# A change to a kernel

A Trainium2 kernel in raw Bass. Each change is traced through the code before it is run; then its result is given, and at the end why.

## The inputs

From the reference program:

~~~python
kernel_name = 'mk_adj_seq_d4_adj_r2_c84df9'
~~~

The reference program's inputs, by name, type and shape:

~~~text
x: float32 [8, 1024, 256]
adj: float32 [8, 1024, 1024]
L0_gnn_fc_w: float32 [256, 256]
L0_gnn_fc_b: float32 [256]
L0_gnn_q_w: float32 [1, 256]
L0_gnn_q_b: float32 [1]
L0_gnn_k_w: float32 [1, 256]
L0_gnn_k_b: float32 [1]
L1_gnn_Wq: float32 [256, 256]
L1_gnn_bq: float32 [256]
L1_gnn_Wk: float32 [256, 256]
L1_gnn_bk: float32 [256]
L1_gnn_Wc: float32 [256, 256]
L1_gnn_gamma: float32 [256]
L1_gnn_beta: float32 [256]
L2_gnn_Wq: float32 [256, 256]
L2_gnn_bq: float32 [256]
L2_gnn_Wk: float32 [256, 256]
L2_gnn_bk: float32 [256]
L2_gnn_Wv: float32 [256, 256]
L2_gnn_bv: float32 [256]
L2_gnn_Wo: float32 [256, 256]
L2_gnn_bo: float32 [256]
L2_gnn_gamma: float32 [256]
L2_gnn_beta: float32 [256]
L3_gnn_Wq: float32 [256, 256]
L3_gnn_bq: float32 [256]
L3_gnn_Wk: float32 [256, 256]
L3_gnn_bk: float32 [256]
L3_gnn_Wv: float32 [256, 256]
L3_gnn_bv: float32 [256]
L3_gnn_Wo: float32 [256, 256]
L3_gnn_bo: float32 [256]
L3_gnn_g1: float32 [256]
L3_gnn_b1: float32 [256]
L3_gnn_g2: float32 [256]
L3_gnn_b2: float32 [256]
L3_gnn_Wf1: float32 [256, 1024]
L3_gnn_bf1: float32 [1024]
L3_gnn_Wf2: float32 [1024, 256]
L3_gnn_bf2: float32 [256]
~~~

## The kernel

This version passes the check below. Parts that the changes do not touch are left out, as marked.

~~~python
from contextlib import ExitStack
import concourse.bass as bass
from concourse import mybir
F32 = mybir.dt.float32
BF16 = mybir.dt.bfloat16
ACT = mybir.ActivationFunctionType
ALU = mybir.AluOpType
AX = mybir.AxisListType
P = 128
N = 1024
D = 256
T = N // P
C = D // P
HALF = 512
H = 8
DK = D // H
FF = 4 * D
F = FF // P
AUG = 3 * DK + 1
LAG = 3
RING = 4
POOL_TILES = (0, 2, 3, 5, 7)
DVE_TILES = tuple(t for t in range(T) if t not in POOL_TILES)
EARLY_EXPS = (1, 2, 5, 6)
EARLY_MASKS = (3, 4, 6, 7)
EPS = 1e-5
AUG_DMAS = 6
AUG_COUNT = 16 * 2 * AUG_DMAS
LOWEST = -3.0e38
LINEAR = [
    ("y1_t", range(4), "AD"), ("q1", range(4), "AD"), ("v1", range(4), "AD"),
    ("y2_t", range(2), "AD"), ("q2.0", range(1), "D"), ("k2.0", range(1), "D"),
# ... lines 33 to 40 left out
PART_UNITS = [(0, 0, 0), (0, 1, 0), (0, 0, 1), (0, 1, 1), (1, 0, 0), (1, 0, 1), (1, 1, 0), (1, 1, 1)]
UPPER = ("proj0", "q2.1", "k2.1", "v2", "q3.1", "k3.1", "v3")
UNITS = [(name, i, owners[i % len(owners)]) for name, units, owners in LINEAR for i in units]
PLACE = {(name, i): at for at, (name, i, _) in enumerate(UNITS)}
N_LIN = len(UNITS)
N_ACT = sum(o == "A" for _, _, o in UNITS)
N_DVE = N_LIN - N_ACT
LIN_BANKS = 4
def bank_of(name, i):
    return PLACE[(name, i)] % LIN_BANKS + (LIN_BANKS if name in UPPER else 0)
CONSTS = 8
NORM_ORDER = [(0, 0, 0), (0, 1, 0), (0, 2, 0), (0, 0, 1), (0, 1, 1), (0, 3, 0), (0, 2, 1), (0, 3, 1),
              *((1, i, 1) for i in range(4))]
SCALED_AFTER = {(1, 0): 0, (2, 0): 1, (0, 1): 2, (2, 1): 3}
NORMS = T + len(NORM_ORDER)
DVE_STEPS = 127
DVE_STEPS_START = 10
def emptied_before(name, i):
    at = PLACE[(name, i)]
    a = sum(o == "A" for _, _, o in UNITS[:at])
    return a, at - a
def build(nc, a, out):
    B = out.shape[0]
    with ExitStack() as ctx:
        def sb(name, shape, dt=F32):
            return ctx.enter_context(nc.sbuf_tensor(name, shape, dt))
        def sem(name):
            return ctx.enter_context(nc.semaphore(name))
        ps = ctx.enter_context(nc.psum_tensor("ps", [P, 8, HALF], F32))
        flat = ps[:, :, :].rearrange("p b n -> p (b n)")
        x_in = sb("x_in", [P, T, D])
        y = sb("y", [P, T, D])
        y_t = sb("y_t", [P, C, N])
        o_t = y_t
        values = sb("values", [P, T, D])
        x_hat = values
        mask = sb("mask", [P, T, N])
        sums_t = sb("sums_t", [P, C, N])
        region_q = sb("region_q", [P, 4096])
        region_k = sb("region_k", [P, 4096])
        region_p = sb("region_p", [P, 4096])
        q_aug = region_q[:, :].bitcast(BF16).rearrange("p (h n) -> p h n", h=H)
        k_aug = region_k[:, :].bitcast(BF16).rearrange("p (h n) -> p h n", h=H)
        probs = region_p[:, :].rearrange("p (r n) -> p r n", r=RING)
        parts = [region_p[:, 0:2 * N].bitcast(BF16).rearrange("p (s n) -> p s n", s=4),
                 sums_t[:, :, :].rearrange("p c n -> p (c n)").bitcast(BF16).rearrange("p (s n) -> p s n", s=4)]
# ... lines 87 to 89 left out
        q_t = region_q[:, 0:C * N].rearrange("p (c n) -> p c n", c=C)
        scores = region_p[:, 0:3 * N].rearrange("p (r n) -> p r n", r=3)
        x_t = region_q[:, 0:C * N].rearrange("p (c n) -> p c n", c=C)
        slack = sums_t
        probs_t = region_k[:, 0:2 * N].rearrange("p (r t q) -> p r t q", r=2, t=T)
        hidden = [region_q[:, :].rearrange("p (f n) -> p f n", f=4),
                  region_k[:, :].rearrange("p (f n) -> p f n", f=4)]
        fcw = region_q[:, 0:C * D].rearrange("p (c n) -> p c n", c=C)
        bias_rep = region_q[:, 1024:1024 + 3 * C * P].rearrange("p (s c n) -> p s c n", s=3, c=C)
        v_head = [sb(f"v_head{i}", [P, T, 2 * DK]) for i in range(2)]
        o_raw = [sb(f"o_raw{i}", [P, HALF]) for i in range(2)]
        row_max = [sb(f"row_max{i}", [P, T]) for i in range(2)]
        row_max_bf = [sb(f"row_max_bf{i}", [P, T], BF16) for i in range(2)]
        max_rows = [sb(f"max_rows{i}", [T, P], BF16) for i in range(2)]
        w = {n: sb(f"w_{n}", [P, C, D + (n == "fc")]) for n in
             ("fc", "q1", "k1", "c1", "q2", "k2", "v2", "o2", "q3", "k3", "v3", "o3")}
        wf1 = sb("wf1", [P, C, FF])
        wf2 = sb("wf2", [P, F, D])
        rows = {n: sb(f"r_{n}", [P, D]) for n in
# ... lines 109 to 124 left out
        ones = sb("ones", [P, P])
# ... lines 126 to 149 left out
        const_made = sem("const_made")
# ... lines 151 to 160 left out
        act_emptied = sem("act_emptied")
# ... lines 162 to 183 left out
        max_done = sem("max_done")
        max_cast = sem("max_cast")
        rows_done = sem("rows_done")
        rows_taken = sem("rows_taken")
        max_row_in = [sem(f"max_row_in{i}") for i in range(2)]
        st_done = sem("st_done")
        exp_done = sem("exp_done")
        masked_dve = sem("masked_dve")
        masked_pool = sem("masked_pool")
        v_ready = sem("v_ready")
        pv_done = sem("pv_done")
        o_out = sem("o_out")
        o_moved = [sem(f"o_moved{i}") for i in range(2)]
        inverted = sem("inverted")
        o_normal = sem("o_normal")
        residual = sem("residual")
        passed = sem("passed")
        stats_ready = sem("stats_ready")
        var_ready = sem("var_ready")
# ... lines 203 to 206 left out
        shifted = sem("shifted")
        normal = sem("normal")
        ff2_done = sem("ff2_done")
        ff2_emptied = sem("ff2_emptied")
        stored = sem("stored")
        per_graph = [(x_loaded, 16), (ones_loaded, 16), (lin_done, PLACE[("x_t", 0)]),
                     (act_emptied, emptied_before("x_t", 0)[0]), (x_biased, 1), (dve_emptied, N_DVE),
                     (dve_step, DVE_STEPS - DVE_STEPS_START), (hi_ready, 8 * C), (nat_done, 2 * H * T),
                     (max_done, 2 * H * T), (st_done, 2 * H * 2 * T), (exp_done, 2 * H * 2 * T),
                     (masked_dve, 2 * H * len(DVE_TILES)), (masked_pool, 2 * H * len(POOL_TILES)),
                     (pv_done, 2 * H * T), (o_normal, 6), (inverted, 4), (residual, 3), (ff2_done, 4), (ff2_emptied, 4), (stored, 64)]
        per_graph += [(s, 32) for s in mask_loaded] + [(s, AUG_COUNT) for s in aug_loaded]
        per_graph += [(s, 16 * H) for s in max_row_in] + [(s, 64 * H) for s in o_moved]
        per_graph += [(s, T) for s in (pen_ready, mask_used, s_done, slack_done, leaky_done, t_dve, y_ready, g_ready,
                                       e_ready, g3_ready)]
        per_graph += [(s, 2 * T) for s in (s_ready, p_ready, t_done, t_act, av_done, av_taken, normal)]
        per_graph += [(s, 2 * H) for s in (max_cast, rows_done, rows_taken, v_ready, o_out)]
        per_graph += [(normal_y, 4), (scaled, 4), (shifted, 4), (power_done, len(NORM_ORDER))]
        per_graph += [(s, NORMS) for s in (stats_ready, var_ready, rstd_ready)]
        def norm_count(b, layer, i, k):
            return b * NORMS + T + NORM_ORDER.index((layer, i, k)) + 1
        def att(b, layer, h, per, c):
            pair, k = h
            return (b * (2 * H) + pair * 2) * per + (layer * H + k) * per + c
        FIRST = (0, 0)
        def ahead(head, n=1):
            pair, k = head
            return pair, k + n
        def rows_moved(b, layer, h, i):
            return att(b, layer, h, 32, -32 * i)
        def max_rows_in(b, layer, h, i):
            return att(b, layer, h, 8, -8 * i)
        def number(head):
            pair, k = head
            return pair * 2 + k
        def times(b, per):
            return b[0] * per + b[1] * per if isinstance(b, tuple) else b * per
        def wait_lin(eng, b, name, i):
            eng.wait_ge(lin_done, times(b, N_LIN) + PLACE[(name, i)] + 1)
        def wait_emptied(eng, b, name, i):
            na, nd = emptied_before(name, i)
            if UNITS[PLACE[(name, i)]][2] == "A":
                eng.wait_ge(act_emptied, times(b, N_ACT) + na + 1)
            else:
                eng.wait_ge(dve_emptied, times(b, N_DVE) + nd + 1)
        def wait_all_emptied(eng, b, name, n):
            na, nd = emptied_before(name, n - 1)
            last_a = UNITS[PLACE[(name, n - 1)]][2] == "A"
            eng.wait_ge(act_emptied, times(b, N_ACT) + na + last_a)
            eng.wait_ge(dve_emptied, times(b, N_DVE) + nd + (not last_a))
        setup_dmas, weight_dmas = [], []
        block = ctx.enter_context(nc.Block())
        @block.sync
        def _(sp):
            def load(dst, src, first=False):
                sp.dma_start(dst, src).then_inc(setup_in if first else weights_in, 16)
                (setup_dmas if first else weight_dmas).append(1)
            def tiled(name):
                return a[name].rearrange("(c p) n -> p c n", p=P)
            def load_row(key, name, first=False):
                load(rows[key][:, :], a[name].rearrange("(a n) -> a n", a=1).broadcast_to([P, D]), first)
            def load_x(at):
                sp.dma_start(x_in[:, :, :], a["x"][at].rearrange("(t p) d -> p t d", p=P)).then_inc(x_loaded, 16)
            def load_adjacency(at, t):
                sp.dma_start(mask[:, t, :], a["adj"][at, t * P:(t + 1) * P, :]).then_inc(mask_loaded[t], 16)
            load(fcw, tiled("L0_gnn_fc_w"), True)
            for key, name in (("q_w", "L0_gnn_q_w"), ("k_w", "L0_gnn_k_w"), ("fc_b", "L0_gnn_fc_b"),
# ... lines 274 to 298 left out
            load(bf1[:, :], a["L3_gnn_bf1_columns"])
            sp.wait_ge(const_made, CONSTS)
            def graph(b, last):
                for t in range(T):
                    sp.wait_ge(mask_used, b * T + t + 1)
                    sp.dma_start(mask[:, t, :], a["adj_t"][b - 1, t * P:(t + 1) * P, :]).then_inc(mask_loaded[t], 16)
                load_x(b - 1 if last else b)
                sp.wait_ge(y_ready, b * T + T)
                sp.dma_start(k_aug[AUG - 1:AUG, :, :], minus_one[:, :]).then_inc(ones_loaded, 16)
                for layer in range(2):
                    def max_row(h):
                        if h >= 2:
                            sp.wait_ge(max_row_in[h % 2], max_rows_in(b, layer, (0, h), h % 2))
                            sp.sem_inc(passed, 1)
                        sp.wait_ge(rows_taken, att(b, layer, (0, h), 1, 1))
                        sp.dma_start(q_aug[AUG - 1:AUG, h, :], max_rows[h % 2][:, :]).then_inc(max_row_in[h % 2], 16)
                    for g in range(C):
                        wait_emptied(sp, b, "k" + "23"[layer] + "." + str(g), 1)
                        q_high, q_low, k_high, k_low = (parts[g][:, s, :] for s in range(4))
                        for j in range(4):
                            for aug, stack in ((q_aug, (q_high, q_low, q_high)), (k_aug, (k_high, k_high, k_low))):
                                for r, part in enumerate(stack):
                                    sp.dma_start(aug[r * DK:(r + 1) * DK, 4 * g + j, :],
                                                 part[j * DK:(j + 1) * DK, :]).then_inc(aug_loaded[4 * g + j], 16)
                            if (g, j) == (1, 0):
                                max_row(0)
                    max_row(1)
                    for h in range(4, H):
                        sp.wait_ge(aug_loaded[h], b * AUG_COUNT + 16 * AUG_DMAS * (layer + 1))
                    sp.sem_inc(passed, 1)
                    for h in range(H):
                        if h + 2 < H:
                            max_row(h + 2)
                        sp.wait_ge(o_out, att(b, layer, (0, h), 1, 1))
                        r, g = DK * (h % 4), h // 4
                        for c in range(2):
                            cut = slice(c * HALF, (c + 1) * HALF)
                            for dst, at in ((o_t, 2 * DK * c), (sums_t, 2 * DK * c + DK)):
                                sp.dma_start(dst[r:r + DK, g, cut], o_raw[h % 2][at:at + DK, :])\
                                  .then_inc(o_moved[h % 2], 16)
                if not last:
                    for t in range(T):
                        load_adjacency(b, t)
                for g in range(4):
                    sp.wait_ge(ff2_emptied, b * 4 + g + 1)
                    sp.dma_start(out[b - 1].rearrange("(t p) d -> p t d", p=P)[:, 2 * g:2 * g + 2, :],
                                 y[:, 2 * g:2 * g + 2, :]).then_inc(stored, 16)
            with sp.Fori(1, B) as b:
                graph(b, False)
            graph(B, True)
            sp.wait_ge(stored, B * 64 + 64)
        @block.tensor
        def _(pe):
            pe.wait_ge(setup_in, 16 * len(setup_dmas))
            for c in range(C):
                for o in range(C):
# ... lines 355 to 369 left out
            pe.wait_ge(setup_dve, 1 + 3 * C + C + 2)
            pe.wait_ge(const_made, CONSTS)
            def turn(name, i, group):
                bank = free_bank(name, i)
                for j in range(4):
                    t = 4 * (i // 2) + j
                    last = nc.tensor.transpose(ps[:, bank, j * P:(j + 1) * P],
                                               group[:, t, (i % 2) * P:(i % 2 + 1) * P], ident[:, :])
                last.then_inc(lin_done, 1)
            def free_bank(name, i):
                bank = bank_of(name, i)
                for before, j, _ in reversed(UNITS[:PLACE[(name, i)]]):
                    if bank_of(before, j) == bank:
                        wait_emptied(pe, graph[0], before, j)
                        return bank
                pe.wait_ge(act_emptied, times(graph[0], N_ACT))
                pe.wait_ge(dve_emptied, times(graph[0], N_DVE))
                return bank
            def nodes_by(name, i, lhs, rhs, tiles):
                bank = 4 + i if name == "ff2" else free_bank(name, i)
                for j in range(2):
                    t = 2 * i + j
                    for c in range(tiles):
                        last = nc.tensor.matmul(ps[:, bank, j * D:(j + 1) * D], lhs(c, t), rhs[:, c, :],
                                                start=(c == 0), stop=(c == tiles - 1))
                last.then_inc(ff2_done if name == "ff2" else lin_done, 1)
            def features_by(name, i, weight, half, m):
                bank = free_bank(name, i)
                for c in range(C):
                    last = nc.tensor.matmul(ps[:, bank, :], weight[:, c, m * P:(m + 1) * P],
                                            y_t[:, c, half * HALF:(half + 1) * HALF],
                                            start=(c == 0), stop=(c == C - 1))
                last.then_inc(lin_done, 1)
            def output_products(b, layer, name):
                def product(i, j, c):
                    return nc.tensor.matmul(ps[:, bank_of(name, i), j * D:(j + 1) * D], y_tile(c, 2 * i + j),
                                            w[name][:, c, :], start=(c == 0), stop=(c == C - 1))
# ... lines 407 to 416 left out
            def y_tile(c, t):
                return y_t[:, c, t * P:(t + 1) * P]
            def attend(b, layer, t):
# ... lines 420 to 429 left out
                if t > 0:
# ... lines 431 to 438 left out
                    last.then_inc(av_done, 1)
            def head(b, layer, h, i, scores_two_ahead, first=False):
                for t in range(T):
                    rows_now = t == 2 and (scores_two_ahead or i == 0)
                    if rows_now:
                        pe.wait_ge(exp_done, att(b, layer, h, 2 * T, 2 * t))
                        rows_of_maxima(b, layer, ahead(h), 1 - i)
                    if scores_two_ahead:
                        scores_for_maximum(b, layer, ahead(h, 2), t)
                    if t == 0:
                        pe.wait_ge(max_row_in[i], max_rows_in(b, layer, ahead(h, 2), i))
                    for c in range(2):
                        if c == 1 and rows_now:
                            pe.wait_ge(rows_taken, att(b, layer, ahead(h), 1, 1))
                        if c == 1 and first and t == 0:
                            pe.wait_ge(rows_taken, att(b, layer, h, 1, 1))
                        pe.wait_ge(exp_done, att(b, layer, h, 2 * T, 2 * t + c - 1))
                        for m in range(2):
                            last = nc.tensor.matmul(ps[64 * m:64 * m + 64, 4 + c, :],
                                                    k_aug[0:AUG, number(h), t * P + 64 * m:t * P + 64 * m + 64],
                                                    q_aug[0:AUG, number(h), c * HALF:(c + 1) * HALF],
                                                    start=True, stop=True)
                        last.then_inc(st_done, 1)
                    if t >= LAG:
                        with_values(b, layer, h, i, t - LAG)
                    elif not first:
                        with_values(b, layer, ahead(h, -1), 1 - i, T - LAG + t)
            def scores_for_maximum(b, layer, h, t, wait=True):
                if wait:
                    pe.wait_ge(max_done, att(b, layer, h, T, t - 1))
                for c in range(2):
                    for m in range(2):
                        last = nc.tensor.matmul(ps[64 * m:64 * m + 64, 2 * (t % 2) + c, :],
                                                q_aug[0:AUG - 1, number(h), t * P + 64 * m:t * P + 64 * m + 64],
                                                k_aug[0:AUG - 1, number(h), c * HALF:(c + 1) * HALF],
                                                start=True, stop=True)
                last.then_inc(nat_done, 1)
            def rows_of_maxima(b, layer, h, i):
                pe.wait_ge(max_cast, att(b, layer, h, 1, 1))
                nc.tensor.transpose(ps[0:T, 5, 0:P // 2].bitcast(BF16), row_max_bf[i][:, :],
                                    ident_bf[:, :]).then_inc(rows_done, 1)
            def with_values(b, layer, h, i, t):
                if t in DVE_TILES:
                    pe.wait_ge(masked_dve, att(b, layer, h, len(DVE_TILES), DVE_TILES.index(t) + 1))
                else:
                    pe.wait_ge(masked_pool, att(b, layer, h, len(POOL_TILES), POOL_TILES.index(t) + 1))
                if t == 0:
                    pe.wait_ge(v_ready, att(b, layer, h, 1, 1))
                    pe.wait_ge(o_out, att(b, layer, h, 1, -1))
                for c in range(2):
                    last = nc.tensor.matmul(ps[64 * c:64 * c + 64, 6 + i, :], v_head[i][:, t, :],
                                            probs[:, t % RING, c * HALF:(c + 1) * HALF],
                                            start=(t == 0), stop=(t == T - 1))
                last.then_inc(pv_done, 1)
            def head_loaded(b, layer, h):
                pe.wait_ge(aug_loaded[h], b * AUG_COUNT + 16 * AUG_DMAS * (layer + 1))
            def heads(b, layer, v):
                head_loaded(b, layer, 0)
                for t in range(T):
                    scores_for_maximum(b, layer, FIRST, t, t >= 2)
# ... lines 499 to 534 left out
            def next_values(b):
                for t in range(T):
                    bank = free_bank("proj0", t)
                    for c in range(C):
                        last = nc.tensor.matmul(ps[:, bank, 0:D + 1], x_t[:, c, t * P:(t + 1) * P], w["fc"][:, c, :],
                                                start=(c == 0), stop=(c == C - 1))
                    last.then_inc(lin_done, 1)
# ... lines 542 to 632 left out
        def _(act):
            def empty_copy(b, name, i, dst):
                wait_lin(act, b, name, i)
                nc.scalar.copy(dst, ps[:, bank_of(name, i), :]).then_inc(act_emptied, 1)
            def empty(b, name, i, dst, func=ACT.Identity, bias=0.0, scale=1.0):
                wait_lin(act, b, name, i)
                nc.scalar.activation(dst, ps[:, bank_of(name, i), :], func, bias=bias,
                                     scale=scale).then_inc(act_emptied, 1)
            def empty_turn(b, name, half):
                dst = y_t[:, 0, half * HALF:(half + 1) * HALF]
                if name == "y2_t":
                    empty_copy(b, name, 2 * half, dst)
                else:
                    k = {"y3_t": "1", "h_t": "2"}[name]
                    empty(b, name, 2 * half, dst, bias=cols["b" + k][:, 0:1], scale=cols["g" + k][:, 0:1])
            def copy_probs(b, layer, t):
                base = b * 2 * T + layer * T
                act.wait_ge(t_done, base + t + 1)
                act.wait_ge(av_done, base + (t - 1 if t >= 2 else 0))
                n = 1 if layer else 2
                nc.scalar.copy(probs_t[:, t % 2, 0:4 * n, :].rearrange("p t q -> p (t q)"),
                               flat[:, 4 * HALF:(4 + n) * HALF]).then_inc(t_act, 1)
            def adjacency_exp(b, t):
                if t >= 2:
                    act.wait_ge(g3_ready, b * T + t - 1)
                nc.scalar.activation(mask_exp[:, t % 2, :], mask[:, t, :], ACT.Exp, bias=minus_ones[:, 0:1],
                                     scale=2.0).then_inc(e_ready, 1)
            def head(b, layer, h, i, first=False, final=False, exps=()):
                for t in range(T):
                    if t == 2 and not final:
                        take_rows(b, layer, ahead(h), 1 - i)
                    for c in range(2):
                        act.wait_ge(st_done, att(b, layer, h, 2 * T, 2 * t + c + 1))
                        if c == 0:
                            act.wait_ge(pv_done, att(b, layer, h, T, t - RING + 1))
                        nc.scalar.activation(probs[:, t % RING, c * HALF:(c + 1) * HALF], ps[:, 4 + c, :], ACT.Exp,
                                             scale=DK ** -0.5).then_inc(exp_done, 1)
                    if t == LAG and not first:
                        take_sums(b, layer, ahead(h, -1), 1 - i)
                    if t in exps:
                        adjacency_exp(b, exps.index(t))
            def take_rows(b, layer, h, i):
                act.wait_ge(rows_done, att(b, layer, h, 1, 1))
                act.wait_ge(max_row_in[i], max_rows_in(b, layer, h, i))
                nc.scalar.copy(max_rows[i][:, :], ps[0:T, 5, 0:P // 2].bitcast(BF16)).then_inc(rows_taken, 1)
            def take_sums(b, layer, h, i):
                act.wait_ge(pv_done, att(b, layer, h, T, T))
                act.wait_ge(o_moved[i], rows_moved(b, layer, h, i))
                nc.scalar.copy(o_raw[i][:, :], ps[:, 6 + i, :]).then_inc(o_out, 1)
            act.wait_ge(const_made, CONSTS)
            def slack_of(b, t):
                act.wait_ge(s_ready, times(b, 2 * T) + t + 1)
                nc.scalar.activation(slack[:, t % 2, :], scores[:, t % 3, :], ACT.Identity,
                                     bias=slack_q[:, t:t + 1], scale=0.01).then_inc(slack_done, 1)
            def exp_of(b, t):
                act.wait_ge(leaky_done, times(b, T) + t + 1)
                nc.scalar.activation(scores[:, t % 3, :], scores[:, t % 3, :], ACT.Exp,
                                     bias=neg_top[:, t:t + 1], accum_out=denom[:, t:t + 1]).then_inc(p_ready, 1)
            def layer0_start(b):
                for t in range(2):
                    slack_of(b, t)
                exp_of(b, 0)
                slack_of(b, 2)
            def layer0(b):
                for t in range(T):
                    copy_probs(b, 0, t)
                    if t + 1 < T:
                        exp_of(b, t + 1)
                    if t + 3 < T:
                        slack_of(b, t + 3)
            def next_keys(b):
                for i in range(4):
                    empty_copy(b, "x_t", i, x_t[:, i % 2, i // 2 * HALF:(i // 2 + 1) * HALF])
                for i in range(2):
                    empty(b, "key0", i, key_row[:, i * HALF:(i + 1) * HALF], bias=qk_const[:, 1:2])
            def next_values(b, tiles):
                for t in tiles:
                    wait_lin(act, b, "proj0", t)
                    bank = bank_of("proj0", t)
                    nc.scalar.copy(values0[:, t, :], ps[:, bank, 0:D])
                    nc.scalar.activation(q_n[:, t:t + 1], ps[:, bank, D:D + 1], ACT.Identity,
                                         bias=qk_const[:, 0:1]).then_inc(act_emptied, 1)
            def whole(b, final):
                layer0(b)
# ... lines 717 to 722 left out
                for t in range(T + 1):
                    if t < T:
                        act.wait_ge(s_ready, b * 2 * T + T + t + 1)
                        s = scores[:, t % 3, :]
                        nc.scalar.activation(s, s, ACT.Exp, bias=neg_top[:, t:t + 1], scale=D ** -0.5,
# ... lines 728 to 730 left out
                for layer in range(2):
                    n = "23"[layer]
                    if layer == 0:
                        empty_turn(b, "y2_t", 0)
                    for u, (g, q_or_k, half) in enumerate(PART_UNITS):
                        if u == 2:
                            empty_turn(b, "y" + n + "_t", 1)
                        name = "qk"[q_or_k] + n
                        wait_lin(act, b, f"{name}.{g}", half)
                        nc.scalar.activation(parts[g][:, 2 * q_or_k, half * HALF:(half + 1) * HALF],
                                             ps[:, bank_of(f"{name}.{g}", half), :], ACT.Identity,
                                             bias=cols["b" + name][:, g:g + 1]).then_inc(hi_ready, 1)
                    for i in range(4):
                        empty_copy(b, "v" + n, i, values[:, 2 * i:2 * i + 2, :].rearrange("p t d -> p (t d)"))
                    take_rows(b, layer, FIRST, 0)
                    for h in range(2):
                        head(b, layer, (0, h), h, h == 0)
                    with act.Fori(1, H // 2 - 1) as pair:
                        for i in range(2):
                            head(b, layer, (pair, i), i)
                    for h in range(H - 2, H):
                        head(b, layer, (0, h), h % 2, final=h == H - 1,
                             exps=EARLY_EXPS if layer == 0 and h == H - 1 else ())
# ... lines 754 to 759 left out
                    for place, (at, i, k) in enumerate(NORM_ORDER):
                        if at == layer:
                            act.wait_ge(rstd_ready, norm_count(b, layer, i, k))
                            for t in (2 * i, 2 * i + 1):
                                last = nc.scalar.activation((y, x_hat)[k][:, t, :], y[:, t, :], ACT.Identity,
# ... lines 765 to 782 left out
            next_values(0, range(T))
            wait_emptied(act, 0, "proj0", T - 1)
            act.sem_inc(act_emptied, N_ACT - emptied_before("proj0", T - 1)[0] - 1)
            layer0_start(1)
# ... lines 787 to 792 left out
        def _(dve):
# ... lines 794 to 797 left out
            def then(ins):
                steps[0] += 1
                ins.then_inc(dve_step, 1)
                dve.wait_ge(dve_step, body[0] * DVE_STEPS + steps[0])
            def row(name, n):
                return rows[name][:, :].rearrange("p (a d) -> p a d", a=1).broadcast_to([P, n, D])
            def unit(name, i):
                wait_lin(dve, graph[0], name, i)
                return ps[:, bank_of(name, i), :]
            def empty_turn(name, half):
                dst = y_t[:, 1, half * HALF:(half + 1) * HALF]
                if name == "y2_t":
                    nc.vector.tensor_copy(dst, unit(name, 2 * half + 1)).then_inc(dve_emptied, 1)
                else:
                    k = {"y3_t": "1", "h_t": "2"}[name]
                    nc.vector.tensor_scalar(dst, unit(name, 2 * half + 1), cols["g" + k][:, 1:2],
                                            cols["b" + k][:, 1:2], ALU.mult, ALU.add).then_inc(dve_emptied, 1)
            def copy_probs(b, t):
                base = b * 2 * T + T
                dve.wait_ge(t_done, base + t + 1)
                dve.wait_ge(av_done, base + (t - 1 if t >= 2 else 0))
                nc.vector.tensor_copy(probs_t[:, t % 2, 4:8, :].rearrange("p t q -> p (t q)"), ps[:, 5, :])\
                  .then_inc(t_dve, 1)
            def variances(tiles, negate=False):
                for t in tiles:
                    last = nc.vector.bn_stats(stats[:, t, :], y[:, t, :])
# ... lines 824 to 833 left out
                nc.vector.tensor_scalar(var_eps[:, tiles[0]:tiles[-1] + 1], mean_var[:, tiles[0]:tiles[-1] + 1, 1],
                                        EPS, None, ALU.add).then_inc(var_ready, 1)
            def normalize(tiles, dst, behind):
                dve.wait_ge(rstd_ready, graph[0] * NORMS + norms[0] - behind + 1)
                for t in tiles:
                    last = nc.vector.tensor_scalar(dst[:, t, :], y[:, t, :], mean_var[:, t, 0:1], rstd[:, t:t + 1],
                                                   ALU.subtract, ALU.mult)
                then(last)
            def heads_moved(b, layer, g):
                for i in range(2):
                    dve.wait_ge(o_moved[i], rows_moved(b, layer, (0, 4 * g + 4 + i), i))
            def invert_sums(g, cut):
                return nc.vector.reciprocal(sums_t[:, g, cut], sums_t[:, g, cut])
            def make_mask3(b, t):
                dve.wait_ge(e_ready, b * T + t + 1)
                if t in DVE_TILES:
                    dve.wait_ge(masked_dve, att(b, 0, (0, H - 1), len(DVE_TILES), DVE_TILES.index(t) + 1))
                else:
                    dve.wait_ge(masked_pool, att(b, 0, (0, H - 1), len(POOL_TILES), POOL_TILES.index(t) + 1))
                nc.vector.scalar_tensor_tensor(mask[:, t, :], mask[:, t, :], 1.0 / 3.0, mask_exp[:, t % 2, :],
                                               ALU.add, ALU.mult).then_inc(g3_ready, 1)
            def head(b, layer, h, i, maxima_two_ahead, spare=None):
                for t in range(T):
                    if maxima_two_ahead:
                        maximum(b, layer, ahead(h, 2), i, t)
                    if t in DVE_TILES:
                        dve.wait_ge(exp_done, att(b, layer, h, 2 * T, 2 * t + 2))
                        p = probs[:, t % RING, :]
                        nc.vector.tensor_tensor(p, p, mask[:, t, :], ALU.mult).then_inc(masked_dve, 1)
                    if spare is not None:
                        spare(t)
                if maxima_two_ahead:
                    cast_maxima(b, layer, ahead(h, 2), i)
            def maximum(b, layer, h, i, t):
                dve.wait_ge(nat_done, att(b, layer, h, T, t + 1))
                nc.vector.tensor_reduce(row_max[i][:, t:t + 1], flat[:, (t % 2) * N:(t % 2 + 1) * N], AX.X, ALU.max)\
                  .then_inc(max_done, 1)
            def cast_maxima(b, layer, h, i):
                dve.wait_ge(max_done, att(b, layer, h, T, T))
                nc.vector.tensor_copy(row_max_bf[i][:, :], row_max[i][:, :]).then_inc(max_cast, 1)
            nc.vector.memset(ones[:, :], 1.0).then_inc(setup_dve, 1)
            nc.vector.memset(minus_one[:, :], -1.0).then_inc(const_made, 1)
            for i in range(2):
                last = nc.vector.memset(v_head[i][:, :, :], 1.0)
            last.then_inc(const_made, 1)
            nc.vector.memset(minus_ones[:, :], -1.0).then_inc(const_made, 1)
            nc.vector.memset(minus_half[:, :], -0.5).then_inc(const_made, 1)
            dve.wait_ge(setup_dve, 1)
            dve.wait_ge(setup_in, 16 * len(setup_dmas))
            for i, key in enumerate(("fc_b", "bv2", "bv3")):
                for c in range(C):
                    nc.vector.tensor_scalar(bias_rep[:, i, c, :], ones[:, :], cols[key][:, c:c + 1], None, ALU.mult)\
                      .then_inc(setup_dve, 1)
            dve.wait_ge(setup_mm, 1)
# ... lines 888 to 894 left out
            for i, key in enumerate(("bo2", "bo3")):
                nc.vector.tensor_tensor(rows[key][:, :], rows[key][:, :], ps[:, 4 + i, 0:D], ALU.add)\
                  .then_inc(const_made, 1)
            dve.wait_ge(const_made, CONSTS)
            def masked_top(b, t):
                s = scores[:, t % 3, :]
# ... lines 901 to 909 left out
            def leaky(b, t):
                s = scores[:, t % 3, :]
                dve.wait_ge(slack_done, times(b, T) + t + 1)
                nc.vector.scalar_tensor_tensor(s, s, q_n[:, t:t + 1], slack[:, t % 2, :], ALU.add, ALU.max)\
                  .then_inc(leaky_done, 1)
# ... lines 915 to 929 left out
            def start(b, before):
                wait_all_emptied(dve, before, "proj0", T)
                then(nc.vector.tensor_scalar(slack_q[:, :], q_n[:, :], 0.01, None, ALU.mult))
                masked_top(b, 0)
                masked_top(b, 1)
                leaky(b, 0)
                masked_top(b, 2)
# ... lines 937 to 1018 left out
                    def invert_quarter(t):
                        if t % 2:
                            quarter = invert_sums(0, slice(t // 2 * D, (t // 2 + 1) * D))
                            if t == T - 1:
                                then(quarter)
                    def make_early_mask(t):
                        if t in EARLY_MASKS:
                            make_mask3(b, EARLY_MASKS.index(t))
# ... lines 1027 to 1067 left out
            assert steps[0] == DVE_STEPS, steps[0]
            dve.wait_ge(weights_in, 16 * len(weight_dmas))
            for f in range(C):
                nc.vector.tensor_scalar(bk1_rep[:, f, :], ones[:, :], cols["bk1"][:, f:f + 1], None, ALU.mult)\
# ... lines 1072 to 1083 left out
        def _(pool):
            for s, per in per_graph:
                pool.sem_inc(s, per)
            nc.gpsimd.memset(ident[:, :], 0.0).then_inc(ident_made, 1)
            nc.gpsimd.memset(ident_bf[:, :], 0.0).then_inc(ident_made, 1)
            pool.wait_ge(ident_made, 2)
            for m in (ident, ident_bf):
                nc.gpsimd.affine_select(out=m[:, :], in_=m[:, :], compare_op=ALU.not_equal, fill=1.0, base=0,
                                        pattern=[[-1, P]], channel_multiplier=1).then_inc(const_made, 1)
            def copy_values(b, layer, h, i):
                pool.wait_ge(pv_done, att(b, layer, h, T, -T))
                pool.sem_inc(passed, 1)
                nc.gpsimd.tensor_copy(v_head[i][:, :, 0:DK], values[:, :, bass.ds(number(h) * DK, DK)]).then_inc(v_ready, 1)
            def head(b, layer, h, i, last=False):
                for t in POOL_TILES:
                    pool.wait_ge(exp_done, att(b, layer, h, 2 * T, 2 * t + 2))
                    p = probs[:, t % RING, :]
                    nc.gpsimd.tensor_tensor(p, p, mask[:, t, :], ALU.mult).then_inc(masked_pool, 1)
                    if t == POOL_TILES[1] and not last:
                        copy_values(b, layer, ahead(h), 1 - i)
            pool.wait_ge(const_made, CONSTS)
            norms = [0]
            def inverse_deviation(b, tiles):
                norms[0] += 1
                pool.wait_ge(var_ready, b * NORMS + norms[0])
                cut = slice(tiles[0], tiles[-1] + 1)
                power = nc.gpsimd.tensor_tensor(rstd[:, cut], var_eps[:, cut], minus_half[:, cut], ALU.pow)
                if norms[0] <= T:
                    power.then_inc(rstd_ready, 1)
                else:
                    power.then_inc(power_done, 1)
                    pool.wait_ge(power_done, b * len(NORM_ORDER) + norms[0] - T)
                    nc.gpsimd.tensor_tensor(shift[:, cut], neg_mean[:, cut], rstd[:, cut], ALU.mult)\
                      .then_inc(rstd_ready, 1)
            def penalties(b, tiles):
                for t in tiles:
                    pool.wait_ge(mask_loaded[t], times(b, 32) + 16)
                    if t >= 3:
                        pool.wait_ge(t_done, times(b, 2 * T) + t - 2)
                    elif t == 0:
                        pool.wait_ge(pv_done, times(b, 2 * H * T))
                    pool.sem_inc(passed, 1)
                    nc.gpsimd.tensor_scalar(scores[:, t % 3, :], mask[:, t, :], -1.0, 1e9, ALU.add, ALU.mult)\
                      .then_inc(pen_ready, 1)
            def add_bias(b, before):
                wait_lin(pool, before, "x_t", 3)
                nc.gpsimd.tensor_tensor(x_in[:, :, :], x_in[:, :, :],
                                        rows["fc_b"][:, :].rearrange("p (a d) -> p a d", a=1)
                                        .broadcast_to([P, T, D]), ALU.add).then_inc(x_biased, 1)
            def whole(b, final):
                norms[0] = 0
                penalties(b, range(3, T))
                for t in range(T):
                    inverse_deviation(b, range(t, t + 1))
                for layer in range(2):
                    wait_all_emptied(pool, b, ("v2", "v3")[layer], 4)
                    copy_values(b, layer, FIRST, 0)
                    nc.gpsimd.tensor_tensor(y[:, :, :], y[:, :, :],
                                            rows[("bo2", "bo3")[layer]][:, :].rearrange("p (a d) -> p a d", a=1)
                                            .broadcast_to([P, T, D]), ALU.add).then_inc(residual, 1)
                    if layer == 0:
                        pool.wait_ge(g_ready, b * T + T)
                    for h in range(2):
                        head(b, layer, (0, h), h)
                    with pool.Fori(1, H // 2 - 1) as pair:
                        for i in range(2):
                            head(b, layer, (pair, i), i)
                    for h in range(H - 2, H):
                        head(b, layer, (0, h), h % 2, h == H - 1)
                    for half in range(2):
                        pool.wait_ge(inverted, b * 4 + layer * 2 + half + 1)
                        cut = slice(half * HALF, (half + 1) * HALF)
                        nc.gpsimd.tensor_tensor(o_t[:, 1, cut], o_t[:, 1, cut], sums_t[:, 1, cut], ALU.mult)\
                          .then_inc(o_normal, 1)
                    for at, i, k in NORM_ORDER:
                        if at == layer:
                            inverse_deviation(b, range(2 * i, 2 * i + 2))
                            if layer == 0 and (i, k) in SCALED_AFTER:
                                u = SCALED_AFTER[(i, k)]
                                part = y[:, 2 * u:2 * u + 2, :]
                                pool.wait_ge(scaled, b * 4 + u + 1)
                                nc.gpsimd.tensor_tensor(part, part,
                                                        rows["beta2"][:, :].rearrange("p (a d) -> p a d", a=1)
                                                        .broadcast_to([P, 2, D]), ALU.add).then_inc(shifted, 1)
                pool.wait_ge(normal, b * 2 * T + 2 * T)
                nc.gpsimd.tensor_tensor(y[:, :, :], y[:, :, :],
                                        rows["bf2"][:, :].rearrange("p (a d) -> p a d", a=1)
                                        .broadcast_to([P, T, D]), ALU.add).then_inc(residual, 1)
                if not final:
                    penalties((b, 1), range(3))
                    add_bias((b, 1), b)
            penalties(1, range(3))
            add_bias(1, 0)
            pool.wait_ge(weights_in, 16 * len(weight_dmas))
            with pool.Fori(1, B) as b:
                whole(b, False)
            whole(B, True)
LAYOUTS = {"L0_fc_wT": "L0_gnn_fc_w", "L2_WqT": "L2_gnn_Wq", "L2_WkT": "L2_gnn_Wk", "L2_WvT": "L2_gnn_Wv",
           "L2_WoT": "L2_gnn_Wo", "L1_WqT": "L1_gnn_Wq", "L1_WkT": "L1_gnn_Wk"}
COLUMNS = ("L0_gnn_q_w", "L0_gnn_k_w", "L0_gnn_fc_b", "L1_gnn_bq", "L1_gnn_bk", "L2_gnn_bq", "L2_gnn_bk", "L2_gnn_bv",
           "L3_gnn_bq", "L3_gnn_bk", "L3_gnn_bv", "L3_gnn_g1", "L3_gnn_b1", "L3_gnn_g2", "L3_gnn_b2", "L3_gnn_bf1")
UNUSED = ("L1_gnn_Wq", "L1_gnn_Wk", "L2_gnn_Wq", "L2_gnn_Wk", "L2_gnn_Wv", "L2_gnn_Wo", *(n for n in COLUMNS if n != "L0_gnn_fc_b"))
def kernel(**inputs):
# ... lines 1187 to 1198 left out
    aps = {name: nc.dram_tensor(f"in_{name}", x.shape, mybir.dt.from_np(x.dtype), kind="ExternalInput").ap()
           for name, x in arrays.items()}
    shape = arrays["x"].shape
    result = nc.dram_tensor("result", shape, F32, kind="ExternalOutput").ap()
# ... lines 1203 to 1206 left out
~~~

## The check

Each version is built for the chip and then run in the instruction-level simulator with its race detector on. The run must end, and the outputs must be finite and agree with the reference within bounds. A version can fail by a data race, a semaphore race, a deadlock, NaN or inf, wrong values, a read of memory that it has not written, or a refusal by the build. The simulator fills memory that was never written with NaN and refuses most reads of bytes that still belong to an earlier tile. The race detector takes semaphore waits and drains, with what follows from them, as order. Queue order serves between TensorE's matmuls and transposes, except in the row-tile case below; on another engine it does not order a compute instruction's write after an earlier compute instruction's read, whatever the distance. It also counts as data races, when nothing orders them, two engines on one PSUM bank and 32-partition quadrant, reads included; two matmuls from different row tiles of one tiling mode into one bank and quadrant; and two Pool instructions in which different Q7 cores both read or both write the same 16 partitions, the cores being counted from each operand's start partition. A wait on an engine's compute instruction covers its earlier compute instructions. Most reads of SBUF or PSUM bytes last written under another tensor's name are refused, padding included.

## Change 1, to the kernel above

~~~diff
--- before.py
+++ after.py
@@ -19,8 +19,14 @@
 AUG = 3 * DK + 1
 LAG = 3
 RING = 4
-POOL_TILES = (0, 2, 3, 5, 7)
-DVE_TILES = tuple(t for t in range(T) if t not in POOL_TILES)
+POOL_TILES = {h: (0, 2, 3, 5, 7) for h in range(H - 2)}
+POOL_TILES[H - 2] = (1, 3, 5, 7)
+POOL_TILES[H - 1] = (1, 3, 5)
+DVE_TILES = {h: tuple(t for t in range(T) if t not in POOL_TILES[h]) for h in range(H)}
+POOL_MASKS = sum(len(POOL_TILES[h]) for h in range(H))
+DVE_MASKS = sum(len(DVE_TILES[h]) for h in range(H))
+def masks_before(tiles, h, t):
+    return sum(len(tiles[g]) for g in range(h)) + tiles[h].index(t)
 EARLY_EXPS = (1, 2, 5, 6)
 EARLY_MASKS = (3, 4, 6, 7)
 EPS = 1e-5
@@ -72,8 +78,10 @@
         y = sb("y", [P, T, D])
         y_t = sb("y_t", [P, C, N])
         o_t = y_t
-        values = sb("values", [P, T, D])
+        shelf = sb("shelf", [P, T * H * (DK + 1) + DK])
+        values = shelf[:, 0:T * D].rearrange("p (t d) -> p t d", t=T)
         x_hat = values
+        head_values = shelf[:, 0:T * H * (DK + 1)].rearrange("p (n k) -> p n k", n=T * H)
         mask = sb("mask", [P, T, N])
         sums_t = sb("sums_t", [P, C, N])
         region_q = sb("region_q", [P, 4096])
@@ -96,7 +104,6 @@
                   region_k[:, :].rearrange("p (f n) -> p f n", f=4)]
         fcw = region_q[:, 0:C * D].rearrange("p (c n) -> p c n", c=C)
         bias_rep = region_q[:, 1024:1024 + 3 * C * P].rearrange("p (s c n) -> p s c n", s=3, c=C)
-        v_head = [sb(f"v_head{i}", [P, T, 2 * DK]) for i in range(2)]
         o_raw = [sb(f"o_raw{i}", [P, HALF]) for i in range(2)]
         row_max = [sb(f"row_max{i}", [P, T]) for i in range(2)]
         row_max_bf = [sb(f"row_max_bf{i}", [P, T], BF16) for i in range(2)]
@@ -190,7 +197,6 @@
         exp_done = sem("exp_done")
         masked_dve = sem("masked_dve")
         masked_pool = sem("masked_pool")
-        v_ready = sem("v_ready")
         pv_done = sem("pv_done")
         o_out = sem("o_out")
         o_moved = [sem(f"o_moved{i}") for i in range(2)]
@@ -213,14 +219,14 @@
                      (act_emptied, emptied_before("x_t", 0)[0]), (x_biased, 1), (dve_emptied, N_DVE),
                      (dve_step, DVE_STEPS - DVE_STEPS_START), (hi_ready, 8 * C), (nat_done, 2 * H * T),
                      (max_done, 2 * H * T), (st_done, 2 * H * 2 * T), (exp_done, 2 * H * 2 * T),
-                     (masked_dve, 2 * H * len(DVE_TILES)), (masked_pool, 2 * H * len(POOL_TILES)),
+                     (masked_dve, 2 * DVE_MASKS), (masked_pool, 2 * POOL_MASKS),
                      (pv_done, 2 * H * T), (o_normal, 6), (inverted, 4), (residual, 3), (ff2_done, 4), (ff2_emptied, 4), (stored, 64)]
         per_graph += [(s, 32) for s in mask_loaded] + [(s, AUG_COUNT) for s in aug_loaded]
         per_graph += [(s, 16 * H) for s in max_row_in] + [(s, 64 * H) for s in o_moved]
         per_graph += [(s, T) for s in (pen_ready, mask_used, s_done, slack_done, leaky_done, t_dve, y_ready, g_ready,
                                        e_ready, g3_ready)]
         per_graph += [(s, 2 * T) for s in (s_ready, p_ready, t_done, t_act, av_done, av_taken, normal)]
-        per_graph += [(s, 2 * H) for s in (max_cast, rows_done, rows_taken, v_ready, o_out)]
+        per_graph += [(s, 2 * H) for s in (max_cast, rows_done, rows_taken, o_out)]
         per_graph += [(normal_y, 4), (scaled, 4), (shifted, 4), (power_done, len(NORM_ORDER))]
         per_graph += [(s, NORMS) for s in (stats_ready, var_ready, rstd_ready)]
         def norm_count(b, layer, i, k):
@@ -239,6 +245,11 @@
         def number(head):
             pair, k = head
             return pair * 2 + k
+        def wait_masked(eng, b, layer, h, t):
+            if t in DVE_TILES[h]:
+                eng.wait_ge(masked_dve, (b * 2 + layer) * DVE_MASKS + masks_before(DVE_TILES, h, t) + 1)
+            else:
+                eng.wait_ge(masked_pool, (b * 2 + layer) * POOL_MASKS + masks_before(POOL_TILES, h, t) + 1)
         def times(b, per):
             return b[0] * per + b[1] * per if isinstance(b, tuple) else b * per
         def wait_lin(eng, b, name, i):
@@ -334,8 +345,9 @@
                         for c in range(2):
                             cut = slice(c * HALF, (c + 1) * HALF)
                             for dst, at in ((o_t, 2 * DK * c), (sums_t, 2 * DK * c + DK)):
-                                sp.dma_start(dst[r:r + DK, g, cut], o_raw[h % 2][at:at + DK, :])\
-                                  .then_inc(o_moved[h % 2], 16)
+                                src = o_raw[h % 2][at:at + DK, :] if dst is o_t else \
+                                    o_raw[h % 2][at:at + 1, :].broadcast_to([DK, HALF])
+                                sp.dma_start(dst[r:r + DK, g, cut], src).then_inc(o_moved[h % 2], 16)
                 if not last:
                     for t in range(T):
                         load_adjacency(b, t)
@@ -478,15 +490,13 @@
                 nc.tensor.transpose(ps[0:T, 5, 0:P // 2].bitcast(BF16), row_max_bf[i][:, :],
                                     ident_bf[:, :]).then_inc(rows_done, 1)
             def with_values(b, layer, h, i, t):
-                if t in DVE_TILES:
-                    pe.wait_ge(masked_dve, att(b, layer, h, len(DVE_TILES), DVE_TILES.index(t) + 1))
-                else:
-                    pe.wait_ge(masked_pool, att(b, layer, h, len(POOL_TILES), POOL_TILES.index(t) + 1))
+                wait_masked(pe, b, layer, number(h), t)
                 if t == 0:
-                    pe.wait_ge(v_ready, att(b, layer, h, 1, 1))
                     pe.wait_ge(o_out, att(b, layer, h, 1, -1))
+                at = (t * H + number(h)) * (DK + 1)
+                values_and_one = shelf[:, at:at + 2 * DK]
                 for c in range(2):
-                    last = nc.tensor.matmul(ps[64 * c:64 * c + 64, 6 + i, :], v_head[i][:, t, :],
+                    last = nc.tensor.matmul(ps[64 * c:64 * c + 64, 6 + i, :], values_and_one,
                                             probs[:, t % RING, c * HALF:(c + 1) * HALF],
                                             start=(t == 0), stop=(t == T - 1))
                 last.then_inc(pv_done, 1)
@@ -740,8 +750,13 @@
                         nc.scalar.activation(parts[g][:, 2 * q_or_k, half * HALF:(half + 1) * HALF],
                                              ps[:, bank_of(f"{name}.{g}", half), :], ACT.Identity,
                                              bias=cols["b" + name][:, g:g + 1]).then_inc(hi_ready, 1)
+                    wait_lin(act, b, "v" + n, 0)
+                    nc.scalar.copy(head_values[:, :, DK], ones[:, 0:T * H])
                     for i in range(4):
-                        empty_copy(b, "v" + n, i, values[:, 2 * i:2 * i + 2, :].rearrange("p t d -> p (t d)"))
+                        wait_lin(act, b, "v" + n, i)
+                        nc.scalar.copy(head_values[:, 2 * H * i:2 * H * (i + 1), 0:DK],
+                                       ps[:, bank_of("v" + n, i), :].rearrange("p (n k) -> p n k", n=2 * H))\
+                          .then_inc(act_emptied, 1)
                     take_rows(b, layer, FIRST, 0)
                     for h in range(2):
                         head(b, layer, (0, h), h, h == 0)
@@ -846,17 +861,14 @@
                 return nc.vector.reciprocal(sums_t[:, g, cut], sums_t[:, g, cut])
             def make_mask3(b, t):
                 dve.wait_ge(e_ready, b * T + t + 1)
-                if t in DVE_TILES:
-                    dve.wait_ge(masked_dve, att(b, 0, (0, H - 1), len(DVE_TILES), DVE_TILES.index(t) + 1))
-                else:
-                    dve.wait_ge(masked_pool, att(b, 0, (0, H - 1), len(POOL_TILES), POOL_TILES.index(t) + 1))
+                wait_masked(dve, b, 0, H - 1, t)
                 nc.vector.scalar_tensor_tensor(mask[:, t, :], mask[:, t, :], 1.0 / 3.0, mask_exp[:, t % 2, :],
                                                ALU.add, ALU.mult).then_inc(g3_ready, 1)
             def head(b, layer, h, i, maxima_two_ahead, spare=None):
                 for t in range(T):
                     if maxima_two_ahead:
                         maximum(b, layer, ahead(h, 2), i, t)
-                    if t in DVE_TILES:
+                    if t in DVE_TILES[h[1]]:
                         dve.wait_ge(exp_done, att(b, layer, h, 2 * T, 2 * t + 2))
                         p = probs[:, t % RING, :]
                         nc.vector.tensor_tensor(p, p, mask[:, t, :], ALU.mult).then_inc(masked_dve, 1)
@@ -873,9 +885,7 @@
                 nc.vector.tensor_copy(row_max_bf[i][:, :], row_max[i][:, :]).then_inc(max_cast, 1)
             nc.vector.memset(ones[:, :], 1.0).then_inc(setup_dve, 1)
             nc.vector.memset(minus_one[:, :], -1.0).then_inc(const_made, 1)
-            for i in range(2):
-                last = nc.vector.memset(v_head[i][:, :, :], 1.0)
-            last.then_inc(const_made, 1)
+            nc.vector.memset(shelf[:, T * H * (DK + 1):], 0.0).then_inc(const_made, 1)
             nc.vector.memset(minus_ones[:, :], -1.0).then_inc(const_made, 1)
             nc.vector.memset(minus_half[:, :], -0.5).then_inc(const_made, 1)
             dve.wait_ge(setup_dve, 1)
@@ -1090,17 +1100,11 @@
             for m in (ident, ident_bf):
                 nc.gpsimd.affine_select(out=m[:, :], in_=m[:, :], compare_op=ALU.not_equal, fill=1.0, base=0,
                                         pattern=[[-1, P]], channel_multiplier=1).then_inc(const_made, 1)
-            def copy_values(b, layer, h, i):
-                pool.wait_ge(pv_done, att(b, layer, h, T, -T))
-                pool.sem_inc(passed, 1)
-                nc.gpsimd.tensor_copy(v_head[i][:, :, 0:DK], values[:, :, bass.ds(number(h) * DK, DK)]).then_inc(v_ready, 1)
-            def head(b, layer, h, i, last=False):
-                for t in POOL_TILES:
+            def head(b, layer, h):
+                for t in POOL_TILES[h[1]]:
                     pool.wait_ge(exp_done, att(b, layer, h, 2 * T, 2 * t + 2))
                     p = probs[:, t % RING, :]
                     nc.gpsimd.tensor_tensor(p, p, mask[:, t, :], ALU.mult).then_inc(masked_pool, 1)
-                    if t == POOL_TILES[1] and not last:
-                        copy_values(b, layer, ahead(h), 1 - i)
             pool.wait_ge(const_made, CONSTS)
             norms = [0]
             def inverse_deviation(b, tiles):
@@ -1137,19 +1141,18 @@
                     inverse_deviation(b, range(t, t + 1))
                 for layer in range(2):
                     wait_all_emptied(pool, b, ("v2", "v3")[layer], 4)
-                    copy_values(b, layer, FIRST, 0)
                     nc.gpsimd.tensor_tensor(y[:, :, :], y[:, :, :],
                                             rows[("bo2", "bo3")[layer]][:, :].rearrange("p (a d) -> p a d", a=1)
                                             .broadcast_to([P, T, D]), ALU.add).then_inc(residual, 1)
                     if layer == 0:
                         pool.wait_ge(g_ready, b * T + T)
                     for h in range(2):
-                        head(b, layer, (0, h), h)
+                        head(b, layer, (0, h))
                     with pool.Fori(1, H // 2 - 1) as pair:
                         for i in range(2):
-                            head(b, layer, (pair, i), i)
+                            head(b, layer, (pair, i))
                     for h in range(H - 2, H):
-                        head(b, layer, (0, h), h % 2, h == H - 1)
+                        head(b, layer, (0, h))
                     for half in range(2):
                         pool.wait_ge(inverted, b * 4 + layer * 2 + half + 1)
                         cut = slice(half * HALF, (half + 1) * HALF)
~~~

### Trace

**Step 1. Hunks.**
- Constants: the tile split becomes per-head dicts, with `POOL_MASKS`, `DVE_MASKS`, `masks_before`.
- `shelf` [P, 2144] is added; `values` and `head_values` become its views.
- `v_head` and `v_ready` are removed, with their seed and wait.
- Seeds of `masked_dve` and `masked_pool` change; `wait_masked` is added.
- SP: the sums DMA reads one row of `o_raw`, broadcast to 32.
- PE: `with_values` takes a 64-column window of `shelf`.
- ACT: a ones column and four strided copies replace the `values` copies.
- DVE: `make_mask3` and `head` use the dicts; the `v_head` memset becomes a pad memset.
- Pool: `copy_values` goes, with its `pv_done` wait and `passed` increment.

**Step 2. Mask counts.** Pool has 6·5+4+3 = 37 per layer and DVE has 64−37 = 27. The seeds are 74 and 54. At b=1, layer 0, head 0, tile 0 the wait is `(1*2+0)*37 + 0 + 1` = 75, the first Pool increment after the seed. Head 3, tile 5: `masks_before` gives 15+3, so 74+19 = 93, the fourth multiplication of head 3. Head 7, tile 7 on DVE: heads 0–5 give 18 and head 6 gives 4, so 22+4+1 = 27, the last. Layer 1 starts at 74+37. The arithmetic matches.

**Step 3. Which key does each engine use?** Pool calls `head` with (0,0), (0,1), then (pair, 0/1) for pairs 1 and 2, then (0,6), (0,7). `POOL_TILES[h[1]]` in the loop takes key 0 or 1, and heads 2 to 5 have the same tuple. The last two get keys 6 and 7. DVE uses `h[1]` too; its calls lie in left-out lines. PE uses `number(h)` as a dict key. A plain (0, h) gives an int, and `ahead(h, -1)` gives h−1. A loop register there would break the lookup at build. The PE calls inside `heads` are partly left out, so this stays undecided. The printed `aug_loaded[h]` in `head_loaded` indexes a Python list by head, which takes an int.

**Step 4. Shelf layout.** Group n = t·8+h occupies [33n, 33n+33). ACT copy i writes groups 16i to 16i+15, columns 0:32. Its PSUM bank holds tiles 2i and 2i+1, 256 columns each, thus 16 groups of 32 in the same order. `head_values[:, :, DK]` is 64 elements, and `ones[:, 0:64]` matches. PE reads [at, at+64): first 0–64, a middle one (t=3, h=4) 924–988, last 2079–2143. Bytes 2112 onward are the pad of 32 set to zero by DVE. Does any read meet unwritten memory? The last column is 2142 and the pad ends at 2143, so it does not. All views carry the name `shelf`.

**Step 5. Meaning of the product.** Output rows 0–31 are values and row 32 is the sum. Rows 33–63 are finite products with the next group's values. For c=1 the sum sits at partition 96. SP reads `at = 2*DK*c + DK`, giving 32 and 96. `dst is o_t` picks the values branch for the first pair and the row branch for `sums_t`. Rows 33–63 reach `o_raw` but are not moved. The results are equal to the former 32 ones columns.

**Step 6. Is the broadcast source legal?** Its partition step is 0 with count 32. The single-row-step rule in the Trainium skill's SBUF page names compute engines. Its DMA page says a source may repeat, with repeats only barred in the destination. The partition is still dim 0. Both sides are 32×512 fp32, and four DMAs of 16 per head preserve 64·H. This is plausible, though the acceptance of `broadcast_to` on an SBUF partition dimension rests on the builder.

**Step 7. Write to PE read.** `v_ready` is gone. PE at t=0 runs `wait_masked`, met by Pool or DVE after `exp_done`, which ACT increments after the ones copy and the four value copies in its stream. A wait on an engine's compute instruction covers its earlier compute instructions, so the unsignalled ones copy is covered. `ones` is written by DVE before its `const_made` increments, and ACT passes `act.wait_ge(const_made, CONSTS)`. PE passes the same wait for the pad. The count remains DVE 4+2 and Pool 2 = 8.

**Step 8. Overwrites of shelf.** The ones copy touches the whole range once `v2` or `v3` unit 0 is ready, earlier than old copy 3 did. Which readers of `x_hat` or earlier `values` could remain? PE transposes feeding `y3_t` precede the v3 products in PE order, since those products need `y_t`; completion of v3 unit 0 covers them. Other readers, if any, are in left-out lines. In the next direction, ACT writes `x_hat` after `rstd_ready`, which depends on statistics of the attention result, thus on `o_moved`, `o_out` and the last `pv_done`. So PE's new reads of `shelf` end first. The four strided copies and the ones column are disjoint.

**Step 9. PSUM.** Each ACT copy reads its bank after `wait_lin` of that unit and increments `act_emptied`, as `empty_copy` did. Four increments remain. PE still writes [64c, 64c+64) of bank 6+i and waits `o_out` at t=0.

**Step 10. Can the new split deadlock?** In head 7, DVE masks 0, 2, 4, 6, 7 and Pool 1, 3, 5. Early masks run on DVE at t = 3, 4, 6, 7; ACT makes exponentials at t = 1, 2, 5, 6. ACT at t=5 waits `g3_ready` 1, from DVE's t=3, which needs tiles 0 and 2, and e_ready 1 from ACT t=1. At t=6 it waits for 2, from DVE's t=4, after exponent tile 4 and Pool tile 1. DVE at t=6 needs e_ready 3, from ACT t=5. At t=7 it needs e_ready 4, from ACT t=6, and Pool tile 3. ACT tile 7 needs `pv_done` through tile 3, which needs Pool only. No cycle appears.

**Step 11. Removed Pool wait.** `pv_done` at −T protected `v_head`, now absent. Pool's in-place multiplication waits `exp_done`, and `penalties` keeps its own `pv_done` wait before writing `scores` over `probs`. `make_mask3` still waits for the layer 0 mask reader of that tile. Successive Pool operands start at partition 0, so cores keep their own partitions.

**Step 12. Space and operands.** `shelf` adds 384 bytes and `v_head` gives back 4096. The ACT reads of PSUM and strided SBUF writes are fp32 and aligned. The stationary operand is [128, 64] fp32 with unit step.

**Step 13. Weighing.** No printed line yields a fault. What could still fail is, first, a build refusal over PE keys or the broadcast source, then an unseen reader of `values`. The riskiest new access is PE's direct read of `shelf` past its own group; it is closed by the pad memset and by `wait_masked` following `exp_done`. The forecast is a pass.

Verdict before the run: it passes the check (chance of passing: 80 in 100).

### Result

The version was refused by the build.

~~~text
ValueError: Cannot broadcast partition dimension for SBTensorHandle or PSumTensorHandle
  line 1206, in kernel: build(nc, aps, result)
  line 270, in build: @block.sync
  line 359, in _: graph(b, False)
  line 349, in graph: o_raw[h % 2][at:at + 1, :].broadcast_to([DK, HALF])
~~~

## Trying a fix

Step 6 named this risk: the message refuses `broadcast_to([DK, HALF])` on `o_raw`, whose slice `at:at + 1` would stretch partition dimension 1 to 32. The repair must repeat that row in a free dimension, `[1, DK, HALF]`, keeping 16384 elements and one DMA. No other printed SBUF broadcast stretches partitions.

~~~diff
--- before.py
+++ after.py
@@ -347,5 +347,6 @@
                             for dst, at in ((o_t, 2 * DK * c), (sums_t, 2 * DK * c + DK)):
                                 src = o_raw[h % 2][at:at + DK, :] if dst is o_t else \
-                                    o_raw[h % 2][at:at + 1, :].broadcast_to([DK, HALF])
+                                    o_raw[h % 2][at:at + 1, :].rearrange("p (a n) -> p a n", a=1)\
+                                    .broadcast_to([1, DK, HALF])
                                 sp.dma_start(dst[r:r + DK, g, cut], src).then_inc(o_moved[h % 2], 16)
                 if not last:
~~~

The partition count stays 1 and the repeat moves to a free dimension, as the bias rows already do. The `max_rows` DMA already joins differently shaped sides, so 1×32×512 into 32×512 should be taken. Semaphore counts and space stay. The refusal came in the SP block, before the PE block was built, so a loop register used as a key in `wait_masked`, or an unseen reader of `values`, could still show. A pass is more likely. Chance of passing: 70 in 100.

The patched version passed the check.

The run confirms that the builder takes the repeat in a free dimension and that the moved sums agree with the reference. Neither the register key nor the unseen reader of `values` that the forecast feared showed up. The patched version was not run on a chip. The patch cures the fault, adds no wait and gives up no part of the change: groups stay 33 columns wide. No other printed line needs mending.

## Why change 1 failed

The rule is the builder's own: dimension 0 of an SBUF or PSUM handle may not be broadcast, whatever the Trainium skill's DMA page allows for a repeated source. It fits the layout, in which dim 0 alone selects partitions. Before the change each sum had 32 real rows from the ones columns of `v_head`, so the DMA read `DK` partitions and needed no broadcast.

On a chip. The build refuses this version, so no program exists and nothing reaches a chip.

The trace in hindsight. Step 6 reached the right line and then let it go, as "plausible, though the acceptance of `broadcast_to` on an SBUF partition dimension rests on the builder". It took the DMA page's permission for repeated sources as support, although leave for a DMA to read data more than once does not settle which access patterns the builder agrees to form. The printed code gave a warning: the visible expansion to P partitions, in `load_row`, starts from the DRAM input `a[name]`, while the visible SBUF broadcasts, such as `row`, insert a free axis and keep P in front. The patched version follows that second form.

Step 13 kept the doubt but ranked it below a pass. Its sentence "No printed line yields a fault" is false, and it named PE's read of `shelf` as the riskiest access instead. Its other doubts, the PE keys and an unseen reader of `values`, did not come true in the passing run.

Two smaller slips do not alter the result. Step 10 says that `pv_done` through tile 3 of head 7 "needs Pool only", but tiles 0 and 2 are masked by DVE. Step 4 says "Bytes 2112 onward"; 2112 is an element index.

To carry over. When a change broadcasts a slice, check which memory the handle lives in and whether the expanded axis is dimension 0. A rule that a DMA source may repeat does not show that the builder accepts a partition broadcast of an SBUF or PSUM handle. Keep the slice's own partition count in front, here one, and put the repeat in a free dimension.
